# A change to a kernel

A Trainium2 kernel in Tile for eight cores. Each change is traced through the code before it is run; then its result is given, and at the end why.

## The inputs

From the reference program:

~~~python
kernel_name = 'mk_audio_tower_d1_tok_audfeat1024_r4_93ba7c'
~~~

The reference program's inputs, by name, type and shape, before any split over the cores:

~~~text
x: bfloat16 [32, 375, 256]
L0_tok_conv_w: bfloat16 [256, 256, 2]
L0_tok_conv_b: bfloat16 [256]
L0_tok_ln_gamma: bfloat16 [256]
L0_tok_ln_beta: bfloat16 [256]
L0_attn_W_q: bfloat16 [256, 256]
L0_attn_W_k: bfloat16 [256, 256]
L0_attn_W_v: bfloat16 [256, 256]
L0_attn_W_o: bfloat16 [256, 256]
L0_attn_W_down_kv: bfloat16 [256, 64]
L0_attn_W_up_k: bfloat16 [64, 256]
L0_attn_W_up_v: bfloat16 [64, 256]
L0_ffn_gate_w: bfloat16 [16, 256]
L0_ffn_Wg: bfloat16 [16, 1024, 256]
L0_ffn_Wu: bfloat16 [16, 1024, 256]
L0_ffn_Wd: bfloat16 [16, 256, 1024]
L0_ffn_Sg: bfloat16 [512, 256]
L0_ffn_Su: bfloat16 [512, 256]
L0_ffn_Sd: bfloat16 [256, 512]
~~~

## The kernel

This version passes the check below.

~~~python
from contextlib import ExitStack
from concourse import mybir
import concourse.bass as bass
from concourse.masks import make_identity
from concourse.kernels.custom_comms.mesh import tile_mesh_einops_device
BF = mybir.dt.bfloat16
F16 = mybir.dt.float16
F32 = mybir.dt.float32
I32 = mybir.dt.int32
AF = mybir.ActivationFunctionType
AL = mybir.AluOpType
AX = mybir.AxisListType
SH = ("core_a", "core_b", "hbm")
G8 = [list(range(8))]
NB, T, D = 4, 188, 256
N = NB * T
CAP = 752
TS = [128] * 5 + [112]
EPS = 1e-5
ROW = 288
ITERS = 11
def input_shard_spec():
    return {
        "x": (SH, None, None),
        "L0_ffn_Wg": (SH, None, None),
        "L0_ffn_Wu": (SH, None, None),
        "L0_ffn_Wd": (SH, None, None),
    }
def kernel(tc, ins, outs):
    nc = tc.nc
    ins = {k: v[tuple(slice(None) for _ in v.shape)] for k, v in ins.items()}
    out = outs[0][:, :, :]
    PE, V, S, P = nc.tensor, nc.vector, nc.scalar, nc.gpsimd
    x = ins["x"]
    table = nc.dram_tensor("tok_table", [8 * 768, ROW // 2], I32)
    dense = nc.dram_tensor("dense_eo", [8 * 768, D], BF)
    fin = nc.dram_tensor("fin_all", [8 * 768, D], BF)
    with tc.sbuf_pool(name="cst", bufs=1) as cst, tc.sbuf_pool(name="wts", bufs=1) as wts:
        S.preload_act_table_set("natural_log_exp_and_others")
        wrm = cst.tile([128, 512], BF, name="wrm")
        V.memset(wrm[:], 0.0)
        identf = cst.tile([128, 128], F32, name="identf")
        make_identity(nc, identf[:])
        ident = cst.tile([128, 128], BF, name="ident")
        V.tensor_copy(ident[:], identf[:])
        halfI = cst.tile([128, 128], BF, name="halfI")
        V.tensor_scalar(halfI[:], identf[:], 0.5, None, AL.mult)
        ones1 = cst.tile([1, 128], BF, name="ones1")
        V.memset(ones1[:], 1.0)
        epsT = cst.tile([128, 1], F32, name="epsT")
        V.memset(epsT[:], EPS)
        def load_nat(name, src, a, w, eng):
            t = wts.tile([128, a, w], BF, name=name)
            eng.dma_start(out=t[:], in_=src.rearrange("(a p) w -> p a w", p=128))
            return t
        h2 = cst.tile([128, 6, D], F32, name="h2")
        xtab_i = cst.tile([128, 6, ROW // 2], I32, name="xtab")
        P.memset(xtab_i[:, 5, :], 0)
        xtab = xtab_i[:].bitcast(BF)
        xnT = cst.tile([128, 2, 768], BF, name="xnT")
        h2T = cst.tile([128, 2, 768], F32, name="h2T")
        rs2 = cst.tile([128, 6], F32, name="rs2")
        gwT = cst.tile([128, 2, 16], F32, name="gwT")
        scw = cst.tile([128, 94], F32, name="scw")
        recvs = [cst.tile([128, 8, 3, D], BF, name=f"recv{c}") for c in range(2)]
        evs = [cst.tile([128, 8, 3, D], BF, name=f"ev{c}") for c in range(2)]
        ress = [cst.tile([128, 3, D], BF, name=f"res{c}") for c in range(2)]
        bones = cst.tile([128, 128], BF, name="bones")
        tri = cst.tile([128, 128], BF, name="tri")
        iot = cst.tile([128, 768], F16, name="iot")
        sval = cst.tile([128, 6], F32, name="sval")
        ones94 = cst.tile([128, 94], BF, name="ones94")
        kv = cst.tile([128, 3], F32, name="kv")
        rc_i = cst.tile([128, 3], I32, name="rc_i")
        with tc.sbuf_pool(name="pa", bufs=1) as pa, tc.sbuf_pool(name="pw", bufs=3) as pw, \
                tc.psum_pool(name="psA", bufs=1) as ps, ExitStack() as early:
            pe = early.enter_context(tc.sbuf_pool(name="pe", bufs=1))
            def sm_():
                return ps.tile([128, 512], F32, name="s", bufs=4)
            def mm():
                return ps.tile([128, 512], F32, name="m", bufs=3)
            def mb():
                return ps.tile([128, 1024], BF, name="m", bufs=3)
            def om():
                return ps.tile([128, 512], F32, name="o", bufs=1)
            fac = pa.tile([128, 192], BF, name="fac")
            facf = pa.tile([128, 192], F32, name="facf")
            P.iota(facf[:], pattern=[[1, 192]], base=-128, channel_multiplier=0, allow_small_or_imprecise_dtypes=True)
            S.activation(facf[:], facf[:], AF.Abs)
            S.activation(fac[:], facf[:], AF.Exp, scale=-0.01)
            dec = pa.tile([128, 2, T], F32, name="dec")
            for i in range(2):
                if i == 0:
                    P.iota(dec[:, 0, :], pattern=[[-1, T]], base=0, channel_multiplier=1, allow_small_or_imprecise_dtypes=True)
                else:
                    for hf in range(2):
                        P.iota(dec[64 * hf:64 * hf + 64, 1, :], pattern=[[-1, T]], base=128, channel_multiplier=1, allow_small_or_imprecise_dtypes=True)
            S.activation(dec[:], dec[:], AF.Abs)
            S.activation(dec[:], dec[:], AF.Exp, scale=-0.01)
            cw = pe.tile([128, 2, 512], BF, name="cw")
            nc.sync.dma_start(out=cw[:], in_=ins["L0_tok_conv_w"].rearrange("(a p) i k -> p a (i k)", p=128))
            xt = pe.tile([128, 6, 512], BF, name="xt")
            for t in (1, 2, 4, 5):
                V.memset(xt[:, t, 256:512], 0.0)
            xf = x.rearrange("b t d -> (b t d)")
            vec3 = pe.tile([1, 3, 256], BF, name="vec3")
            for b in range(NB):
                g0 = b * T
                segs = []
                g = g0
                while g < g0 + T - 1:
                    e = min(g0 + T - 1, (g // 128 + 1) * 128)
                    segs.append((g, e))
                    g = e
                for (s, e) in segs:
                    off = b * 375 * 256 + (s - g0) * 512
                    nc.sync.dma_start(
                        out=xt[s % 128:s % 128 + (e - s), s // 128, :],
                        in_=xf[off:off + (e - s) * 512].rearrange("(p f) -> p f", f=512),
                    )
                if b == 0:
                    for i, nme in enumerate(("L0_tok_conv_b", "L0_tok_ln_gamma", "L0_tok_ln_beta")):
                        nc.sync.dma_start(out=vec3[:, i, :], in_=ins[nme].rearrange("(p f) -> p f", p=1))
                l = g0 + T - 1
                off = b * 375 * 256 + 187 * 512
                P.dma_start(
                    out=xt[l % 128:l % 128 + 1, l // 128, 0:256],
                    in_=xf[off:off + 256].rearrange("(p f) -> p f", f=256),
                )
            wk = load_nat("wk", ins["L0_attn_W_k"], 2, 256, nc.sync)
            wv = load_nat("wv", ins["L0_attn_W_v"], 2, 256, nc.sync)
            wdn = load_nat("wdn", ins["L0_attn_W_down_kv"], 2, 64, nc.sync)
            wup = wts.tile([64, 2, 256], BF, name="wup")
            nc.sync.dma_start(out=wup[:, 0, :], in_=ins["L0_attn_W_up_k"])
            nc.sync.dma_start(out=wup[:, 1, :], in_=ins["L0_attn_W_up_v"])
            wq = load_nat("wq", ins["L0_attn_W_q"], 2, 256, nc.sync)
            wo = load_nat("wo", ins["L0_attn_W_o"], 2, 256, nc.sync)
            gw = wts.tile([16, 256], BF, name="gw")
            nc.sync.dma_start(out=gw[:], in_=ins["L0_ffn_gate_w"])
            sg = load_nat("sg", ins["L0_ffn_Sg"], 4, 256, nc.sync)
            su = load_nat("su", ins["L0_ffn_Su"], 4, 256, nc.sync)
            sd = load_nat("sd", ins["L0_ffn_Sd"], 2, 512, nc.sync)
            wge, wue, wde = [], [], []
            for e in range(2):
                wge.append(load_nat(f"wge{e}", ins["L0_ffn_Wg"][e], 8, 256, nc.sync))
                wue.append(load_nat(f"wue{e}", ins["L0_ffn_Wu"][e], 8, 256, nc.sync))
                wde.append(load_nat(f"wde{e}", ins["L0_ffn_Wd"][e], 2, 1024, nc.sync))
            onesk = pa.tile([128, 2], F32, name="onesk")
            V.memset(onesk[:, 0:1], 1.0)
            P.memset(onesk[:, 1:2], 1.0)
            for hf in range(2):
                P.affine_select(out=onesk[64 * hf:64 * hf + 64, 1:2], in_=onesk[64 * hf:64 * hf + 64, 1:2], pattern=[[0, 1]],
                                compare_op=AL.is_ge, fill=0.0, base=59, channel_multiplier=-1)
            zT = pa.tile([128, 2, NB, 192], BF, name="zT")
            P.memset(zT[:, :, :, 188:192], 0.0)
            VA = []
            for b in range(NB):
                va = pa.tile([128, 16, 17], BF, name=f"va{b}")
                vb = pa.tile([128, 8, 2, 17], BF, name=f"vb{b}")
                P.memset(va[:, :, 16:17], 1.0)
                V.memset(vb[:], 0.0)
                for hf in range(2):
                    r = slice(64 * hf, 64 * hf + 64)
                    P.tensor_copy(vb[r, :, hf, 16:17], onesk[r, 1:2].unsqueeze(1).broadcast_to([64, 8, 1]))
                VA.append((va, vb))
            rcall = pa.tile([128, NB, 2, 2, 8], F32, name="rcall")
            P.memset(rcall[:], 1.0)
            lgp = pa.tile([128, 6, 16], F32, name="lgp")
            P.memset(lgp[:, 5, :], 0.0)
            wc = pe.tile([128, 4, 256], BF, name="wc")
            gb = pe.tile([128, 512], F32, name="gb")
            wkv = pe.tile([128, 2, 256], BF, name="wkv")
            wkvT = pe.tile([128, 2, 256], BF, name="wkvT")
            wlT = pe.tile([64, 256], BF, name="wlT")
            wqp = pe.tile([128, 2, 4, 4, 32], BF, name="wqp")
            wkp = pe.tile([128, 2, 4, 4, 32], BF, name="wkp")
            V.memset(wqp[:], 0.0)
            V.memset(wkp[:], 0.0)
            wvp = pa.tile([128, 2, 256], BF, name="wvp")
            gwf = pa.tile([16, 256], F32, name="gwf")
            gsum = pa.tile([16, 1], F32, name="gsum")
            gm = pa.tile([16, 1], F32, name="gm")
            xT = pe.tile([128, 6, 4, 128], BF, name="xT")
            def warm(k):
                w_ = sm_()
                for _ in range(k):
                    PE.matmul(w_[:], lhsT=wrm[:, 0:128], rhs=wrm[:], start=True, stop=True)
            def cw_tr():
                pt = mb()
                for k in range(2):
                    for ih in range(2):
                        for ot in range(2):
                            kt = k * 2 + ih
                            PE.transpose(
                                pt[:, kt * 256 + ot * 128: kt * 256 + ot * 128 + 128],
                                cw[:, ot, bass.ds(ih * 256 + k, 128, step=2)],
                                ident[:],
                            )
                S.copy(wc[:].rearrange("p a b -> p (a b)"), pt[:])
            def gb_mm():
                pg = mm()
                PE.matmul(pg[:], lhsT=ones1[:], rhs=vec3[:, 1:3, :].rearrange("p a b -> p (a b)"), start=True, stop=True)
                S.copy(gb[:], pg[:])
            def comp1():
                V.tensor_tensor(wkv[:], wk[:], wv[:], AL.add)
                pt = mb()
                for it in range(2):
                    for mt in range(2):
                        PE.transpose(pt[:, mt * 256 + it * 128: mt * 256 + it * 128 + 128],
                                     wkv[:, it, mt * 128:mt * 128 + 128], ident[:])
                S.copy(wkvT[:].rearrange("p a b -> p (a b)"), pt[:, 0:512])
            def comp2():
                pl = mm()
                for mt in range(2):
                    PE.matmul(pl[0:64, 0:256], lhsT=wdn[:, mt, :], rhs=wkvT[:, mt, :], start=(mt == 0), stop=(mt == 1))
                S.copy(wlT[:], pl[0:64, 0:256])
            def comp3():
                for it in range(2):
                    V.tensor_copy(wqp[:, it, :, :, 0:16], wq[:, it, :].rearrange("p (g j d) -> p g j d", g=4, j=4))
                    pk = mm()
                    for i in range(2):
                        PE.matmul(pk[:, i * 256:(i + 1) * 256], lhsT=wlT[:, it * 128:it * 128 + 128], rhs=wup[:, i, :], start=True, stop=True)
                    V.tensor_copy(wkp[:, it, :, :, 0:16], pk[:, 0:256].rearrange("p (g j d) -> p g j d", g=4, j=4))
                    S.copy(wvp[:, it, :], pk[:, 256:512])
            def gate_w():
                V.tensor_scalar(gwf[:], gw[:], 1.0, None, AL.mult, AL.add, accum_out=gsum[:])
                V.tensor_scalar(gm[:], gsum[:], 1.0 / 256, None, AL.mult)
                V.tensor_scalar(gwf[:], gwf[:], gm[:], None, AL.subtract)
                pgt = mm()
                for i in range(2):
                    PE.transpose(pgt[:, i * 16:(i + 1) * 16], gwf[:, i * 128:(i + 1) * 128], identf[0:16, 0:16])
                V.tensor_copy(gwT[:].rearrange("p a b -> p (a b)"), pgt[:, 0:32])
            def x_tr(t):
                n = TS[t]
                pt = ps.tile([128, 1024], BF, name="s", bufs=4)
                for kt in range(4):
                    PE.transpose(pt[:, kt * 128:kt * 128 + n], xt[0:n, t, kt * 128:kt * 128 + 128], ident[0:n, 0:n])
                src = pt[:, 0:512].rearrange("p (b c) -> p b c", b=4)[:, :, 0:n]
                if t % 2:
                    S.copy(xT[:, t, :, 0:n], src)
                else:
                    V.tensor_copy(xT[:, t, :, 0:n], src)
            h = pa.tile([128, 6, D], F32, name="h")
            z = pa.tile([128, 6, D], BF, name="z")
            def stats(src, n, rs):
                st = pw.tile([128, 6], F32, name="st", bufs=6)
                ag = pw.tile([128, 2], F32, name="ag", bufs=6)
                lv = pw.tile([128, 1], F32, name="lv", bufs=6)
                V.bn_stats(st[0:n], src)
                V.bn_aggr(ag[0:n], st[0:n])
                S.activation(lv[0:n], ag[0:n, 1:2], AF.Ln, bias=epsT[0:n])
                S.activation(rs, lv[0:n], AF.Exp, scale=-0.5)
                return ag
            rsT = pa.tile([128, 2, 6], F32, name="rsT")
            def tok_conv(t, pc):
                n = TS[t]
                PE.matmul(pc[0:n, 0:256], lhsT=ones1[:, 0:n], rhs=vec3[:, 0, :], start=True, stop=False, skip_group_check=True)
                for kt in range(4):
                    ih = kt % 2
                    PE.matmul(pc[0:n, 0:256], lhsT=xT[:, t, kt, 0:n], rhs=wc[:, kt, :], start=False, stop=False, skip_group_check=True)
                    PE.matmul(pc[0:n, ih * 128:ih * 128 + 128], lhsT=xT[:, t, kt, 0:n], rhs=halfI[:], start=False, stop=(kt == 3), skip_group_check=True)
            def tok_z(t):
                n = TS[t]
                pz = mb()
                for i in range(2):
                    PE.transpose(pz[:, i * 128:i * 128 + n], z[0:n, t, i * 128:i * 128 + 128], ident[0:n, 0:n])
                g = t * 128
                while g < t * 128 + n:
                    b = g // T
                    e = min(t * 128 + n, (b + 1) * T)
                    S.copy(zT[:, :, b, g - b * T:e - b * T],
                           pz[:, 0:256].rearrange("p (i c) -> p i c", i=2)[:, :, g - t * 128:e - t * 128])
                    g = e
            def tok(*grp):
                pcs, ags = {}, {}
                for t in grp:
                    pcs[t] = sm_()[:, 0:256]
                    tok_conv(t, pcs[t])
                for t in grp:
                    ags[t] = stats(pcs[t][0:TS[t]], TS[t], rsT[0:TS[t], 0, t:t + 1])
                for t in grp:
                    n = TS[t]
                    V.scalar_tensor_tensor(h[0:n, t, :], pcs[t][0:n], ags[t][0:n, 0:1], gb[0:n, 0:256], AL.subtract, AL.mult)
                for t in grp:
                    n = TS[t]
                    V.scalar_tensor_tensor(h[0:n, t, :], h[0:n, t, :], rsT[0:n, 0, t:t + 1], gb[0:n, 256:512], AL.mult, AL.add)
                for t in grp:
                    ags[t] = stats(h[0:TS[t], t, :], TS[t], rsT[0:TS[t], 1, t:t + 1])
                for t in grp:
                    n = TS[t]
                    V.tensor_scalar(z[0:n, t, :], h[0:n, t, :], ags[t][0:n, 0:1], rsT[0:n, 1, t:t + 1], AL.subtract, AL.mult)
            def zero_fill():
                zero = cst.tile([128, 1536], BF, name="zero")
                P.tensor_scalar(zero[:], xT[:, 0:3, :, :].rearrange("p a b c -> p (a b c)"), 0.0, None, AL.mult)
                for i in range(8):
                    nc.sync.dma_start(
                        out=dense[i * 768:(i + 1) * 768, :].rearrange("(p a) d -> p (a d)", p=128),
                        in_=zero[:],
                    )
            def index_consts():
                P.memset(bones[:], 0.0)
                P.memset(bones[0:64, 0:64], 1.0)
                P.memset(bones[64:128, 64:128], 1.0)
                P.affine_select(out=tri[:], in_=bones[:], pattern=[[1, 128]], compare_op=AL.is_gt, fill=0.0, base=0, channel_multiplier=-1)
                P.iota(iot[:], pattern=[[1, 768]], base=0, channel_multiplier=0, allow_small_or_imprecise_dtypes=True)
                P.iota(sval[:], pattern=[[128, 6]], base=0, channel_multiplier=1, allow_small_or_imprecise_dtypes=True)
                P.memset(ones94[:], 1.0)
                P.iota(kv[:], pattern=[[1, 3]], base=1, channel_multiplier=0, allow_small_or_imprecise_dtypes=True)
                P.iota(rc_i[:, 0:1], pattern=[[0, 1]], base=0, channel_multiplier=1)
                V.tensor_scalar(rc_i[:, 1:2], rc_i[:, 0:1], 3, 7, AL.logical_shift_right, AL.bitwise_and)
                V.tensor_scalar(rc_i[:, 2:3], rc_i[:, 0:1], 7, None, AL.bitwise_and)
            oT = pa.tile([128, 2, N], BF, name="oT")
            QT, KT, Q2, K2 = [], [], [], []
            for b in range(NB):
                QT.append(pa.tile([128, 4, T], BF, name=f"qt{b}"))
                KT.append(pa.tile([128, 4, 192], BF, name=f"kt{b}"))
                Q2.append(pa.tile([128, 4, T], BF, name=f"q2{b}"))
                K2.append(pa.tile([128, 4, 192], BF, name=f"k2{b}"))
            def qk(b, gp):
                gs = slice(gp * 2, gp * 2 + 2)
                pq, pk = mm(), mm()
                for gi in range(2):
                    g = gp * 2 + gi
                    for i in range(2):
                        PE.matmul(pq[:, gi * T:(gi + 1) * T], lhsT=wqp[:, i, g, :, :].rearrange("p j d -> p (j d)"), rhs=zT[:, i, b, 0:T], start=(i == 0), stop=(i == 1))
                S.copy(QT[b][:, gs, :].rearrange("p a b -> p (a b)"), pq[:, 0:2 * T])
                for gi in range(2):
                    g = gp * 2 + gi
                    for i in range(2):
                        PE.matmul(pk[:, gi * 192:(gi + 1) * 192], lhsT=wkp[:, i, g, :, :].rearrange("p j d -> p (j d)"), rhs=zT[:, i, b, :], start=(i == 0), stop=(i == 1))
                V.tensor_copy(KT[b][:, gs, :].rearrange("p a b -> p (a b)"), pk[:, 0:384])
                P.tensor_tensor(Q2[b][:, gs, :], QT[b][:, gs, :], fac[:, 0:T].unsqueeze(1).broadcast_to([128, 2, T]), AL.mult)
                P.tensor_tensor(K2[b][:, gs, :], KT[b][:, gs, :], fac[:].unsqueeze(1).broadcast_to([128, 2, 192]), AL.mult)
            def vproj(b):
                va, vb = VA[b]
                pv = mm()
                for i in range(2):
                    PE.matmul(pv[:, 0:256], lhsT=zT[:, i, b, 0:128], rhs=wvp[:, i, :], start=(i == 0), stop=(i == 1))
                for hf in range(2):
                    for i in range(2):
                        PE.matmul(pv[64 * hf:64 * hf + 64, 256:512], lhsT=zT[:, i, b, 128:192], rhs=wvp[:, i, :], start=(i == 0), stop=(i == 1), skip_group_check=True)
                S.copy(va[:, :, 0:16], pv[:, 0:256].rearrange("p (h d) -> p h d", h=16))
                for hf in range(2):
                    r = slice(64 * hf, 64 * hf + 64)
                    (V.tensor_copy if hf else S.copy)(vb[r, :, hf, 0:16], pv[r, 256:512].rearrange("p (m f d) -> p m f d", m=8, f=2)[:, :, hf, :])
            def score(b, hh, u):
                qt, kt_, q2, k2 = QT[b], KT[b], Q2[b], K2[b]
                su_ = [sm_(), sm_()]
                near = [(kt_, qt, 0, 128), (k2, q2, 128, T)] if u < 2 else [(kt_, qt, 128, T), (k2, q2, 0, 128)]
                for (kk, qq, q0, q1) in near:
                    for gi in range(2):
                        g = hh * 2 + gi
                        c = gi * T
                        for bank in range(2):
                            if u < 2:
                                r = slice(32 * (u * 2 + bank), 32 * (u * 2 + bank) + 32)
                                PE.matmul(su_[bank][:, c + q0:c + q1], lhsT=kk[r, g, 0:128], rhs=qq[r, g, q0:q1], start=True, stop=True, skip_group_check=True)
                            else:
                                for hf in range(2):
                                    r = slice(32 * (bank * 2 + hf), 32 * (bank * 2 + hf) + 32)
                                    PE.matmul(su_[bank][64 * hf:64 * hf + 64, c + q0:c + q1], lhsT=kk[r, g, 128:192], rhs=qq[r, g, q0:q1], start=True, stop=True, skip_group_check=True)
                q0, q1 = (0, 128) if u < 2 else (128, T)
                pe_ = pw.tile([128, 4, T], BF, name=f"pp{u}")
                for bank in range(2):
                    sv = su_[bank][:, 0:2 * T].rearrange("p (b q) -> p b q", b=2)[:, :, q0:q1]
                    V.tensor_tensor(sv, sv, dec[:, u // 2, q0:q1].unsqueeze(1).broadcast_to([128, 2, q1 - q0]), AL.mult)
                    S.activation(pe_[:, 2 * bank:2 * bank + 2, :].rearrange("p a q -> p (a q)"), su_[bank][:, 0:2 * T], AF.Exp, scale=1.0 / 16)
                return pe_
            def pv_mm(b, hh, Pt, o, gi):
                va, vb = VA[b]
                g = hh * 2 + gi
                for m in range(2):
                    for (qi, q0, q1) in ((0, 0, 128), (1, 128, T)):
                        n = q1 - q0
                        c0 = qi * 136 + (gi * 4 + 2 * m) * 17
                        PE.matmul(o[0:n, c0:c0 + 34], lhsT=Pt[2][:, m * 2 + gi, q0:q1], rhs=vb[:, g * 2 + m, :, :].rearrange("p f d -> p (f d)"), start=True, stop=False, skip_group_check=True)
                        for f in range(2):
                            PE.matmul(o[0:n, c0 + 17 * f:c0 + 17 * f + 17], lhsT=Pt[m][:, f * 2 + gi, q0:q1], rhs=va[:, g * 4 + 2 * m + f, :], start=False, stop=True, skip_group_check=True)
            def pv_norm(b, hh, o):
                on = pw.tile([128, 2, 128], BF, name="on")
                for (qi, n) in ((0, 128), (1, 60)):
                    V.reciprocal(rcall[0:n, b, hh, qi, :], o[0:n, qi * 136:qi * 136 + 136].rearrange("p (h d) -> p h d", d=17)[:, :, 16])
                for (qi, n) in ((0, 128), (1, 60)):
                    ov = o[0:n, qi * 136:qi * 136 + 136].rearrange("p (h d) -> p h d", d=17)
                    V.tensor_tensor(on[0:n, qi, :].rearrange("p (h d) -> p h d", d=16), ov[:, :, 0:16],
                                    rcall[0:n, b, hh, qi, :].unsqueeze(2).broadcast_to([n, 8, 16]), AL.mult)
                return on
            def pv_tr(b, hh, on):
                pt = mb()
                for (qi, n) in ((0, 128), (1, 60)):
                    PE.transpose(pt[:, qi * 128:qi * 128 + n], on[0:n, qi, :], ident[0:n, 0:n])
                S.copy(oT[:, hh, b * T:(b + 1) * T], pt[:, 0:T])
            agp = {}
            def post_a(t):
                n = TS[t]
                pw_ = mm()
                for i in range(2):
                    PE.matmul(pw_[0:n, 0:256], lhsT=oT[:, i, t * 128:t * 128 + n], rhs=wo[:, i, :], start=(i == 0), stop=(i == 1))
                V.tensor_tensor(h2[0:n, t, :], pw_[0:n, 0:256], h[0:n, t, :], AL.add)
                agp[t] = stats(h2[0:n, t, :], n, rs2[0:n, t:t + 1])
            phs = {}
            def post_b1(t):
                n = TS[t]
                phs[t] = ph = mm()
                for i in range(2):
                    PE.transpose(ph[:, i * 128:i * 128 + n], h2[0:n, t, i * 128:i * 128 + 128], identf[0:n, 0:n])
                S.copy(h2T[:, :, t * 128:t * 128 + n], ph[:, 0:256].rearrange("p (i c) -> p i c", i=2)[:, :, 0:n])
            def post_b2(t):
                n = TS[t]
                ph = phs[t]
                for i in range(2):
                    PE.matmul(ph[0:n, 256:272], lhsT=h2T[:, i, t * 128:t * 128 + n], rhs=gwT[:, i, :], start=(i == 0), stop=(i == 1))
                V.tensor_scalar(lgp[0:n, t, :], ph[0:n, 256:272], rs2[0:n, t:t + 1], None, AL.mult)
            def post_xn(t):
                n = TS[t]
                V.tensor_scalar(xtab[0:n, t, 0:256], h2[0:n, t, :], agp[t][0:n, 0:1], rs2[0:n, t:t + 1], AL.subtract, AL.mult)
            def post_c(t):
                n = TS[t]
                pt = mb()
                for i in range(2):
                    PE.transpose(pt[:, i * 128:i * 128 + n], xtab[0:n, t, i * 128:i * 128 + 128], ident[0:n, 0:n])
                S.copy(xnT[:, :, t * 128:t * 128 + n], pt[:, 0:256].rearrange("p (i c) -> p i c", i=2)[:, :, 0:n])
            mx = pa.tile([128, 6], F32, name="mx")
            sm = pa.tile([128, 6], F32, name="sm")
            wt = pa.tile([128, 6, 16], F32, name="wt")
            wtT = pa.tile([16, N], F32, name="wtT")
            def gate(t0, t1):
                nt = t1 - t0
                V.tensor_reduce(mx[:, t0:t1], lgp[:, t0:t1, :], AX.X, AL.max)
                V.tensor_tensor(wt[:, t0:t1, :], lgp[:, t0:t1, :], mx[:, t0:t1].unsqueeze(2).broadcast_to([128, nt, 16]), AL.subtract)
                S.activation(wt[:, t0:t1, :], wt[:, t0:t1, :], AF.Exp)
                V.tensor_reduce(sm[:, t0:t1], wt[:, t0:t1, :], AX.X, AL.add)
                V.reciprocal(sm[:, t0:t1], sm[:, t0:t1])
                V.tensor_tensor(wt[:, t0:t1, :], wt[:, t0:t1, :], sm[:, t0:t1].unsqueeze(2).broadcast_to([128, nt, 16]), AL.mult)
                pt = mm()
                w = 0
                for t in range(t0, t1):
                    n = TS[t]
                    PE.transpose(pt[0:16, w:w + n], wt[0:n, t, :], identf[0:n, 0:n])
                    w += n
                S.copy(wtT[:, t0 * 128:t0 * 128 + w], pt[0:16, 0:w])
                P.tensor_copy(xtab[:, t0:t1, 256:288].bitcast(F32), wt[:, t0:t1, :])
            def L(f, *a):
                return lambda: f(*a)
            fill = {
                (0, 0): [[L(tok, 3)], [L(qk, 1, 0)], []],
                (0, 1): [[L(tok_z, 3), L(tok, 4)], [L(qk, 1, 1)], [L(vproj, 1)]],
                (1, 0): [[L(tok_z, 4), L(tok, 5)], [L(qk, 2, 0)], []],
                (1, 1): [[L(post_a, 0)], [L(tok_z, 5), L(post_b1, 0)], [L(qk, 2, 1), L(post_b2, 0), L(post_xn, 0)]],
                (2, 0): [[L(vproj, 2)], [L(post_c, 0)], []],
                (2, 1): [[L(qk, 3, 0)], [L(post_a, 1)], [L(post_b1, 1)]],
                (3, 0): [[L(post_b2, 1), L(post_xn, 1), L(qk, 3, 1)], [L(vproj, 3)], [L(post_c, 1)]],
                (3, 1): [[L(post_a, 2), L(post_a, 3)], [L(post_b1, 2)], [L(post_b1, 3)]],
            }
            with tc.manual_schedule(engines={mybir.EngineType.PE}):
                warm(8)
                cw_tr()
                x_tr(0)
                warm(4)
                x_tr(1)
                x_tr(2)
                gb_mm()
                tok(0, 1)
                comp1()
                tok(2)
                x_tr(3)
                warm(2)
                comp2()
                x_tr(4)
                x_tr(5)
                warm(2)
                comp3()
                warm(4)
                tok_z(0)
                tok_z(1)
                warm(1)
                qk(0, 0)
                warm(2)
                tok_z(2)
                qk(0, 1)
                vproj(0)
                gate_w()
                zero_fill()
                index_consts()
                prev = None
                for b in range(NB):
                    for hh in range(2):
                        f = fill[(b, hh)]
                        Pt = [score(b, hh, 0)]
                        if prev:
                            o = om()
                            pv_mm(*prev, o, 0)
                        for x_ in f[0]:
                            x_()
                        Pt.append(score(b, hh, 1))
                        if prev:
                            pv_mm(*prev, o, 1)
                            on = pv_norm(prev[0], prev[1], o)
                        for x_ in f[1]:
                            x_()
                        Pt.append(score(b, hh, 2))
                        if prev:
                            pv_tr(prev[0], prev[1], on)
                        for x_ in f[2]:
                            x_()
                        prev = (b, hh, Pt)
                o = om()
                pv_mm(*prev, o, 0)
                pv_mm(*prev, o, 1)
                on = pv_norm(prev[0], prev[1], o)
                post_b2(2)
                post_b2(3)
                pv_tr(prev[0], prev[1], on)
                post_xn(2)
                post_xn(3)
                post_a(4)
                post_a(5)
                gate(0, 4)
                post_c(2)
                post_b1(4)
                post_b1(5)
                post_c(3)
                post_b2(4)
                post_b2(5)
                gate(4, 6)
                post_xn(4)
                post_xn(5)
            early.close()
            bad = pa.tile([128, 2], BF, name="bad")
            scrf = pa.tile([128, 2, 128], BF, name="scrf")
            rcf = rcall[:].rearrange("p b x q h -> p (b x q h)")
            V.tensor_scalar(scrf[:, 0, :], rcf, 1e-25, None, AL.is_ge, AL.add, accum_out=bad[:, 0:1])
            V.tensor_scalar(scrf[:, 1, :], rcf, 1e25, None, AL.is_le, AL.add, accum_out=bad[:, 1:2])
            onec = pa.tile([128, 1], BF, name="onec")
            P.memset(onec[:], 1.0)
            pf = mm()
            PE.matmul(pf[0:1, 0:2], lhsT=onec[:], rhs=bad[:], start=True, stop=True)
            fl = pa.tile([1, 4], F32, name="fl")
            V.tensor_scalar(fl[:, 0:2], pf[0:1, 0:2], 128 * 128 - 0.5, None, AL.is_ge, AL.add, accum_out=fl[:, 2:3])
            fli = pa.tile([1, 1], I32, name="fli")
            V.tensor_copy(fli[:], fl[:, 2:3])
            ok = nc.values_load(fli[0:1, 0:1], engines=(mybir.EngineType.Pool, mybir.EngineType.Activation, mybir.EngineType.PE, mybir.EngineType.DVE))
            with tc.If(ok < 2):
                with tc.sbuf_pool(name="px", bufs=1) as px:
                    for b in range(NB):
                        va, vb = VA[b]
                        for (qi, q0, n) in ((0, 0, 128), (1, 128, 60)):
                            sx = px.tile([128, 16, T], F32, name="sx")
                            for hp in range(8):
                                p1 = mm()
                                for k in range(2):
                                    hd = hp * 2 + k
                                    g, jj = hd // 4, hd % 4
                                    r = slice(32 * jj, 32 * jj + 16)
                                    PE.matmul(p1[0:n, k * T:(k + 1) * T], lhsT=QT[b][r, g, q0:q0 + n], rhs=KT[b][r, g, 0:T], start=True, stop=True, skip_group_check=True)
                                V.tensor_tensor(sx[0:n, hp * 2:hp * 2 + 2, :], p1[0:n, 0:2 * T].rearrange("p (a k) -> p a k", a=2),
                                                dec[0:n, qi, :].unsqueeze(1).broadcast_to([n, 2, T]), AL.mult)
                            xm = px.tile([128, 3, 16], F32, name="xm")
                            V.tensor_reduce(xm[0:n, 0, :], sx[0:n], AX.X, AL.max)
                            V.tensor_tensor(sx[0:n], sx[0:n], xm[0:n, 0, :].unsqueeze(2).broadcast_to([n, 16, T]), AL.subtract)
                            xp = px.tile([128, 16, T], BF, name="xp")
                            S.activation(xp[0:n], sx[0:n], AF.Exp, scale=1.0 / 16)
                            V.tensor_reduce(xm[0:n, 1, :], xp[0:n], AX.X, AL.add)
                            V.reciprocal(xm[0:n, 2, :], xm[0:n, 1, :])
                            pT = px.tile([128, 16, 128], BF, name="pT")
                            pB = px.tile([128, 8, 128], BF, name="pB")
                            for q in range(2):
                                p2 = mb()
                                for k in range(8):
                                    PE.transpose(p2[:, k * 128:k * 128 + n], xp[0:n, q * 8 + k, 0:128], ident[0:n, 0:n])
                                S.copy(pT[:, q * 8:q * 8 + 8, 0:n], p2[:].rearrange("p (k c) -> p k c", k=8)[:, :, 0:n])
                            p3 = mb()
                            for f in range(2):
                                for m in range(8):
                                    PE.transpose(p3[64 * f:64 * f + 60, m * 128:m * 128 + n], xp[0:n, m * 2 + f, 128:T], ident[0:n, 0:n])
                            for f in range(2):
                                S.copy(pB[64 * f:64 * f + 60, :, 0:n], p3[64 * f:64 * f + 60, :].rearrange("p (k c) -> p k c", k=8)[:, :, 0:n])
                            p4 = mm()
                            for hd in range(16):
                                m, f = hd // 2, hd % 2
                                PE.matmul(p4[0:n, hd * 16:hd * 16 + 16], lhsT=pT[:, hd, 0:n], rhs=va[:, hd, 0:16], start=True, stop=False, skip_group_check=True)
                                PE.matmul(p4[0:n, hd * 16:hd * 16 + 16], lhsT=pB[64 * f:64 * f + 60, m, 0:n], rhs=vb[64 * f:64 * f + 60, m, f, 0:16], start=False, stop=True, skip_group_check=True)
                            xo = px.tile([128, 256], BF, name="xo")
                            V.tensor_tensor(xo[0:n].rearrange("p (h d) -> p h d", d=16), p4[0:n, 0:256].rearrange("p (h d) -> p h d", d=16),
                                            xm[0:n, 2, :].unsqueeze(2).broadcast_to([n, 16, 16]), AL.mult)
                            p5 = mb()
                            for i in range(2):
                                PE.transpose(p5[:, i * 128:i * 128 + n], xo[0:n, i * 128:i * 128 + 128], ident[0:n, 0:n])
                            S.copy(oT[:, :, b * T + q0:b * T + q0 + n], p5[:, 0:256].rearrange("p (i q) -> p i q", i=2)[:, :, 0:n])
                    for t in range(6):
                        post_a(t)
                        post_b1(t)
                        post_b2(t)
                        post_xn(t)
                        if t < 4:
                            post_c(t)
                    gate(0, 3)
                    gate(3, 6)
            tile_mesh_einops_device(
                tc, scw[:], wtT[:],
                rearrange="R (S e) (c t) -> S (e R c) t", sizes=dict(e=2, c=8),
                replica_groups=G8, strict_dest=True, stream="a",
            )
            for t in (4, 5):
                post_c(t)
            tile_mesh_einops_device(
                tc, table[:, :].rearrange("(r t p) f -> r t p f", r=8, t=6), xtab_i[:],
                repeat="R p t f -> S R t p f", replica_groups=G8, stream="b",
            )
        with tc.sbuf_pool(name="pb", bufs=1) as pb, tc.sbuf_pool(name="pq", bufs=3) as pq, \
                tc.psum_pool(name="psB", bufs=1, reuse_waits="tile") as ps:
            def mm():
                return ps.tile([128, 512], F32, name="m", bufs=8)
            def mb():
                return ps.tile([128, 1024], BF, name="m", bufs=8)
            units = []
            def tr(name, src, ka, kb):
                dst = pb.tile([128, kb, ka * 128], BF, name=name)
                per = 8 // ka
                def unit(b0):
                    pt = mb()
                    for bb in range(per):
                        for a in range(ka):
                            PE.transpose(pt[:, (bb * ka + a) * 128:(bb * ka + a + 1) * 128], src[:, a, (b0 + bb) * 128:(b0 + bb + 1) * 128], ident[:])
                    S.copy(dst[:, b0:b0 + per, :].rearrange("p a b -> p (a b)"), pt[:])
                for b0 in range(0, kb, per):
                    units.append(lambda b0=b0: unit(b0))
                return dst
            wT = []
            for e in range(2):
                wT.append((tr(f"wgT{e}", wge[e], 8, 2), tr(f"wuT{e}", wue[e], 8, 2), tr(f"wdT{e}", wde[e], 2, 8)))
            sgT = tr("sgT", sg, 4, 2)
            suT = tr("suT", su, 4, 2)
            sdT = tr("sdT", sd, 2, 4)
            def glu(name, gT, uT, xTr, ni):
                hT = pb.tile([128, ni, CAP], BF, name=name)
                for i in range(ni):
                    for c in range(2):
                        pg, pu = mm(), mm()
                        for (pp, ww) in ((pg, gT), (pu, uT)):
                            for k in range(2):
                                PE.matmul(pp[:, 0:376], lhsT=ww[:, k, i * 128:i * 128 + 128], rhs=xTr[:, k, c * 376:c * 376 + 376], start=(k == 0), stop=(k == 1))
                        gg = pq.tile([128, 376], BF, name="gg")
                        S.activation(gg[:], pg[:, 0:376], AF.Gelu)
                        V.tensor_tensor(hT[:, i, c * 376:c * 376 + 376], pu[:, 0:376], gg[:], AL.mult)
                return hT
            gdum = pb.tile([128, 1], F32, name="gdum")
            S.activation(gdum[:], scw[:, 0:1], AF.Gelu)
            with tc.manual_schedule(engines={mybir.EngineType.PE}):
                lo = pb.tile([128, 1], F32, name="lo")
                cand = pb.tile([128, 3], F32, name="cand")
                V.memset(lo[:], 0.0)
                V.tensor_scalar(cand[:], kv[:], 0.25, None, AL.mult)
                units.pop(0)()
                units.pop(0)()
                for it in range(ITERS):
                    step = 0.25 ** (it + 1)
                    cnt = pq.tile([128, 3], BF, name="cnt")
                    for k in range(3):
                        scr = pq.tile([128, 94], BF, name="scr")
                        V.tensor_scalar(scr[:], scw[:], cand[:, k:k + 1], None, AL.is_ge, AL.add, accum_out=cnt[:, k:k + 1])
                    pc = mm()
                    PE.matmul(pc[:, 0:3], lhsT=bones[:], rhs=cnt[:], start=True, stop=True)
                    if it < ITERS - 1:
                        units.pop(0)()
                    base = pq.tile([128, 3], F32, name="base")
                    V.tensor_scalar(base[:], kv[:], step * 0.25, lo[:], AL.mult, AL.add)
                    nn = pq.tile([128, 1], F32, name="nn")
                    sc3 = pq.tile([128, 3], F32, name="sc3")
                    V.tensor_scalar(sc3[:], pc[:, 0:3], CAP - 0.5, None, AL.is_ge, AL.add, accum_out=nn[:])
                    if it + 1 < ITERS:
                        ncand = pq.tile([128, 3], F32, name="cand2")
                        V.scalar_tensor_tensor(ncand[:], nn[:].broadcast_to([128, 3]), step, base[:], AL.mult, AL.add)
                        cand = ncand
                    nlo = pq.tile([128, 1], F32, name="lo2")
                    V.scalar_tensor_tensor(nlo[:], nn[:], step, lo[:], AL.mult, AL.add)
                    lo = nlo
                cum = pb.tile([128, 94], F32, name="cum")
                cumt = pb.tile([128, 94], F32, name="cumt")
                gt = pb.tile([128, 94], BF, name="gt")
                ge = pb.tile([128, 94], BF, name="ge")
                sel = pb.tile([128, 94], BF, name="sel")
                tt = pb.tile([128, 94], BF, name="tt")
                cgt = pb.tile([128, 2], BF, name="cgt")
                hi = pb.tile([128, 1], F32, name="hi")
                V.tensor_scalar(hi[:], lo[:], 0.25 ** ITERS, None, AL.add)
                V.tensor_scalar(gt[:], scw[:], hi[:], None, AL.is_ge, AL.add, accum_out=cgt[:, 0:1])
                V.tensor_scalar(ge[:], scw[:], lo[:], None, AL.is_ge)
                V.tensor_tensor(tt[:], ge[:], gt[:], AL.subtract)
                V.tensor_tensor_scan(cumt[:], ones94[:], tt[:], 0.0, AL.mult, AL.add)
                V.tensor_copy(cgt[:, 1:2], cumt[:, 93:94])
                pq_ = mm()
                PE.matmul(pq_[:, 0:1], lhsT=bones[:], rhs=cgt[:, 0:1], start=True, stop=False, skip_group_check=True)
                PE.matmul(pq_[:, 0:1], lhsT=tri[:], rhs=cgt[:, 1:2], start=False, stop=True, skip_group_check=True)
                quota = pb.tile([128, 1], F32, name="quota")
                V.tensor_scalar(quota[:], pq_[:, 0:1], -1.0, CAP + 0.5, AL.mult, AL.add)
                V.scalar_tensor_tensor(tt[:], cumt[:], quota[:], tt[:], AL.is_le, AL.mult)
                V.tensor_tensor(sel[:], gt[:], tt[:], AL.add)
                V.tensor_tensor_scan(cum[:], ones94[:], sel[:], 0.0, AL.mult, AL.add)
                cntb = pb.tile([128, 1], BF, name="cntb")
                V.tensor_copy(cntb[:], cum[:, 93:94])
                po = mm()
                PE.matmul(po[:, 0:1], lhsT=tri[:], rhs=cntb[:], start=True, stop=True)
                off = pb.tile([128, 1], F32, name="off")
                end = pb.tile([128, 1], F32, name="end")
                Gx = pb.tile([128, 96], F16, name="Gx")
                Gn = pb.tile([128, 96], F16, name="Gn")
                A1 = pb.tile([128, 768], F16, name="A1")
                A2 = pb.tile([128, 768], F16, name="A2")
                V.tensor_copy(Gx[:, 94:96], rc_i[:, 1:3])
                V.tensor_copy(off[:], po[:, 0:1])
                V.tensor_scalar(end[:], cum[:, 93:94], off[:], None, AL.add)
                V.tensor_scalar(A1[:, 0:384], iot[:, 0:384], off[:], None, AL.is_ge)
                V.tensor_scalar(Gx[:, 0:94], cum[:], off[:], None, AL.add)
                V.tensor_scalar(Gn[:], Gx[:], -1.0, None, AL.mult)
                V.tensor_scalar(A2[:, 0:384], iot[:, 0:384], end[:], None, AL.is_ge)
                idx = {}
                xg_i = pb.tile([128, 12, ROW // 2], I32, name="xg")
                xg = xg_i[:].bitcast(BF)
                for e in range(2):
                    q = slice(64 * e, 64 * e + 64)
                    for hf in range(2):
                        pj = mm()
                        for c in range(3):
                            cc = hf * 3 + c
                            PE.matmul(pj[:, c * 96:(c + 1) * 96], lhsT=A1[q, cc * 128:cc * 128 + 128], rhs=Gx[q, :], start=True, stop=False, skip_group_check=True)
                            PE.matmul(pj[:, c * 96:(c + 1) * 96], lhsT=A2[q, cc * 128:cc * 128 + 128], rhs=Gn[q, :], start=False, stop=True, skip_group_check=True)
                        if units:
                            units.pop(0)()
                        pjv = pj[:, 0:288].rearrange("p (c j) -> p c j", c=3)
                        cmp = pq.tile([128, 3, 94], BF, name="cmp")
                        jj = pq.tile([128, 3], F32, name="jj")
                        rcb = pq.tile([128, 3, 2], F32, name="rcb")
                        ix = pb.tile([128, 3], I32, name=f"ix{e}{hf}")
                        V.tensor_tensor(cmp[:], pjv[:, :, 0:94], sval[:, hf * 3:hf * 3 + 3].unsqueeze(2).broadcast_to([128, 3, 94]), AL.is_le)
                        V.tensor_copy(rcb[:], pjv[:, :, 94:96])
                        V.tensor_reduce(jj[:], cmp[:], AX.X, AL.add)
                        V.scalar_tensor_tensor(jj[:], rcb[:, :, 0], 768.0, jj[:], AL.mult, AL.add)
                        V.scalar_tensor_tensor(ix[:], rcb[:, :, 1], 94.0, jj[:], AL.mult, AL.add)
                        if (e, hf) == (0, 0):
                            V.tensor_scalar(A1[:, 384:768], iot[:, 384:768], off[:], None, AL.is_ge)
                            V.tensor_scalar(A2[:, 384:768], iot[:, 384:768], end[:], None, AL.is_ge)
                        for c in range(3):
                            n = TS[hf * 3 + c]
                            i = e * 6 + hf * 3 + c
                            idx[i] = ix[0:n, c:c + 1]
                            P.indirect_dma_start(
                                out=xg_i[0:n, i, :], out_offset=None, in_=table[:, :],
                                in_offset=bass.IndirectOffsetOnAxis(ap=idx[i], axis=0),
                            )
            pid = V.partition_id()
            scat = []
            wsl = pb.tile([128, 12], F32, name="wsl")
            eo = pb.tile([128, 12, D], BF, name="eo")
            for e in range(2):
                gT, uT, dT = wT[e]
                xgT = pb.tile([128, 2, 768], BF, name=f"xgT{e}")
                for c3 in range(2):
                    pt = mb()
                    for c in range(3):
                        i = e * 6 + c3 * 3 + c
                        n = TS[c3 * 3 + c]
                        for k in range(2):
                            PE.transpose(pt[:, k * 384 + c * 128:k * 384 + c * 128 + n], xg[0:n, i, k * 128:k * 128 + 128], ident[0:n, 0:n])
                    w = 384 if c3 == 0 else 368
                    S.copy(xgT[:, :, c3 * 384:c3 * 384 + w], pt[:, 0:768].rearrange("p (k c) -> p k c", k=2)[:, :, 0:w])
                hE = glu("hE", gT, uT, xgT, 8)
                for (t0, t1, n) in ((0, 5, 128), (5, 6, 112)):
                    V.tensor_copy(wsl[0:n, e * 6 + t0:e * 6 + t1],
                                  xg[0:n, e * 6 + t0:e * 6 + t1, 256:288].bitcast(F32)[:, :, bass.ds(pid * 2 + e, 1)].rearrange("p t o -> p (t o)"))
                for c in range(6):
                    n = TS[c]
                    i = e * 6 + c
                    pd = mm()
                    for k in range(8):
                        PE.matmul(pd[0:n, 0:256], lhsT=hE[:, k, c * 128:c * 128 + n], rhs=dT[:, k, :], start=(k == 0), stop=(k == 7))
                    S.activation(eo[0:n, i, :], pd[0:n, 0:256], AF.Copy, scale=wsl[0:n, i:i + 1])
                    si = P.indirect_dma_start(
                        out=dense[:, :], out_offset=bass.IndirectOffsetOnAxis(ap=idx[i], axis=0),
                        in_=eo[0:n, i, :], in_offset=None,
                        compute_op=AL.bypass if e == 0 else AL.add,
                    )
                    for prev in scat[e * 6:]:
                        tc.declare_no_dep(si.ins, prev.ins, reason="different rows")
                    scat.append(si)
            hS = glu("hS", sgT, suT, xnT, 4)
            for t in range(6):
                n = TS[t]
                pd = mm()
                for i in range(4):
                    PE.matmul(pd[0:n, 0:256], lhsT=hS[:, i, t * 128:t * 128 + n], rhs=sdT[:, i, :], start=(i == 0), stop=(i == 3))
                V.tensor_tensor(h2[0:n, t, :], pd[0:n, 0:256], h2[0:n, t, :], AL.add)
            P.memset(ress[1][:, 2, :], 0.0)
            dv = dense[:, :].rearrange("(s t p) d -> s t p d", s=8, t=6)
            for c in range(2):
                with tc.collective(replica_groups=G8, shared_outs=[recvs[c][:]], sems=1, stream=f"a{c}") as cc:
                    (rs_,) = cc.sems
                    cc.remote_dma_broadcast_einops(recvs[c][:], dv[:, 3 * c:3 * c + 3, :, :], remote_sem=rs_, rearrange="R S t p d -> S p R t d")
                    snd = [i for i in nc.cur_bb.bb.instructions if "RemoteDMABroadcast" in type(i).__name__][-1]
                    for si in scat:
                        tc.add_manual_dep(snd, si.ins.name, mybir.DependencyInfo(mybir.DependencyClass.Sync, mybir.DependencyReason.DATA), reason="scattered rows")
                    cc.wait_inc(rs_, 16, acquire=[recvs[c][:]])
            of = out.rearrange("b t d -> (b t) d").rearrange("(r n) d -> r n d", r=8)
            for c in range(2):
                for t in range(3 * c, 3 * c + 3):
                    n = TS[t]
                    pr = mm()
                    for r in range(8):
                        PE.matmul(pr[0:n, 0:256], lhsT=ident[0:n, 0:n], rhs=recvs[c][0:n, r, t - 3 * c, :], start=(r == 0), stop=(r == 7))
                    V.tensor_tensor(ress[c][0:n, t - 3 * c, :], pr[0:n, 0:256], h2[0:n, t, :], AL.add)
                tile_mesh_einops_device(
                    tc, evs[c][:], ress[c][:],
                    repeat="R p t d -> S p R t d", replica_groups=G8, stream=f"b{c}",
                )
                for r in range(8):
                    eng = nc.sync if r % 2 else S
                    k = 3 if c == 0 else 2
                    eng.dma_start(out=of[r, 384 * c:384 * c + 128 * k, :].rearrange("(t p) d -> p t d", p=128), in_=evs[c][:, r, 0:k, :])
                    if c == 1:
                        eng.dma_start(out=of[r, 640:752, :], in_=evs[c][0:112, r, 2, :])
~~~

## The check

Each version is built for the chip and then run in the instruction-level simulator with its race detector on. The run must end, and the outputs must be finite and agree with the reference within bounds. A version can fail by a data race, a semaphore race, a deadlock, NaN or inf, wrong values, a read of memory that it has not written, or a refusal by the build. The simulator fills memory that was never written with NaN and refuses most reads of bytes that still belong to an earlier tile. Tile gives a tile its slot at its first write; tiles of one tag take their slots in the order in which the code first writes them, while other ready work may be reordered; a deadlock over slots is found when the kernel is built.

## Change 1, to the kernel above

~~~diff
--- before.py
+++ after.py
@@ -540,7 +540,7 @@
             fli = pa.tile([1, 1], I32, name="fli")
             V.tensor_copy(fli[:], fl[:, 2:3])
             ok = nc.values_load(fli[0:1, 0:1], engines=(mybir.EngineType.Pool, mybir.EngineType.Activation, mybir.EngineType.PE, mybir.EngineType.DVE))
-            with tc.If(ok < 2):
+            with tc.If(ok < 3):
                 with tc.sbuf_pool(name="px", bufs=1) as px:
                     for b in range(NB):
                         va, vb = VA[b]
~~~

### Trace

1. The diff has one hunk. `with tc.If(ok < 2):` becomes `with tc.If(ok < 3):`. It alters the condition guarding the exact-softmax fallback. Touched when taken, among others: pool `px` (tags `sx`, `xm`, `xp`, `pT`, `pB`, `xo`), PSUM tag `m` of `psA`, `oT`, then `h2`, `rs2`, `h2T`, `lgp`, `xtab`, `xnT`, `wt`, `wtT`.

2. What values can `ok` take? `V.tensor_scalar(fl[:, 0:2], pf[0:1, 0:2], 128 * 128 - 0.5, None, AL.is_ge, AL.add, accum_out=fl[:, 2:3])` gives two flags, each 0 or 1, and their sum. So `fl[:, 2:3]` is 0, 1 or 2, and `ok` likewise. Before, the block ran for 0 and 1; now 2 < 3 is also true, so it always runs. The passing version with good data gives 2: `rcall` has 4*2*2*8 = 128 columns, 128 partitions, memset to 1.0, so 16384 elements each inside [1e-25, 1e25] exceed 16383.5. The block was skipped there and is now executed.

3. Is the fallback then correct on its own? Scores: `QT[b][r, g, ...]` with `r = slice(32 * jj, 32 * jj + 16)`, K=16 rows; `wqp` packs head g*4+j at rows 32j..32j+15. hd//4 = g, hd%4 = jj. Row starts 0, 32, 64, 96 are legal. Output `p1[0:n, k*188:(k+1)*188]`, 376 columns fp32 = 1504 bytes, within one bank. `start=True` on both halves clears bits only, and neither accumulates.

4. PE row tiles: k=0 and k=1 use different row tiles (jj 0 and 1, or 2 and 3) writing one bank, `p1`. The PSUM page of the Trainium skill says different row tiles may not access the same bank at once. Is this a collision? In the main path, `score` places u*2+bank in separate banks, with gi repeating the same row group in each bank, which is deliberate avoidance for u < 2. For u=2, the two hf in one bank use different row tiles but different output partitions 0-63 and 64-127, different quadrants. In the fallback, `p1` gets row tile 32*jj of K=16 and then the next one, both writing partitions 0..n-1 of one bank. That is the pattern the skill describes as raising an error on hardware, and Tile orders two TensorE instructions by queue only.

5. Does the rest of the fallback share that pattern? `p4`: for each hd, a K=128 matmul then a K=60 matmul at row 0 or row 64 into the same bank. The K=128 matmul spans all rows, so it overlaps each neighbour's row groups. `pv_mm` writes only K=128. For f=0, rows 0-63, then the next K=128 spans everything. Consecutive small ones are always separated by a full one. So only `p1` has adjacent disjoint row tiles.

6. Are bytes written? `KT[b][r, g, 0:T]` and `QT` are fully written by `qk`. `dec[0:n, qi, :]`: for qi=1, n=60, partitions written 0-63 by hf=0 with base 128. Correct |q-k| by symmetry. `pB` rows 64f..64f+59 are written and read alike. `vb[64f:64f+60, m, f, 0:16]` is written from `pv`, value head m*2+f. `p3` output to partitions 64f of 60 rows, transpose of n×60. `pT` columns 0:n. All read areas are written.

7. Values: softmax of sx/16 with max subtracted before the scale, matching exp(sv/16). The sum is over 188 keys from `xp`, and normalisation follows. `oT` columns b*188+q0. Heads: `xo` column hd*16+d; transposed i=0..1, matching `hh` = head//8. Agrees with the main path.

8. Post: `post_a` recomputes `h2` from `h`, live in `pa`. `post_c(t)` for t<4, then 4 and 5 after. `gate(0,3)` and `gate(3,6)`: `wtT[:, 384:...]` width 368, up to 752. `lgp[:, 5]` rows 112-127 remain 0. The stats tags have 6 buffers with `agp[t]` used at once. Finite.

9. Space: `px` takes sx 12032, xm 192, xp 6016, pT 4096, pB 2048, xo 512 bytes, about 24.9 KB after `early.close()`. It was allocated in the passing build too, so nothing grows. `bufs=1` slot reuse is sequential: sx is last read by the Exp before the next write.

10. Does the simulator treat step 4 as a bank conflict? The two `p1` matmuls write disjoint columns 0-187 and 188-375; the skill describes the hazard on silicon, while whether the race detector models it is not shown. TensorE matmuls complete in program order by the same skill.

11. Forecast: the fallback computes the same function and should stay within bounds; the riskiest access is the pair of `p1` writes from neighbouring row tiles, closed only by TensorE's in-order PSUM writes and disjoint columns. A bank conflict is the main residual risk.

Verdict before the run: it passes the check (chance of passing: 66 in 100).

### Result

The version failed with a data race.

~~~text
concourse.bass_interp.WorkerRaceCondition: Worker process crashed during simulation: 1 (exit code 1), 2 (exit code 1), 3 (exit code 1), 4 (exit code 1), 5 (exit code 1), 6 (exit code 1), 7 (exit code 1), 8 (exit code 1)
Worker 1 raised bass_rust.PsumBankConflict: PSUM bank conflict (core 0): PE WRITE(m_1638) and the earlier PE WRITE(m_1638) both use PSUM bank 4, partitions 0-31, and nothing orders them: the earlier instruction is PE instruction #1444 and engine PE is only synchronized with PE instructions through #1442. PSUM collision: two Tensor Engine matmuls from different row tiles (stationary operands at SBUF partitions 0 and 32, tiling mode 32x128) write the same PSUM bank quadrant (partitions 0-127 and 0-127) without ordering. The PE array runs different row tiles of one tiling mode concurrently; on tr [cut]
Prior Instruction I-1639 :  PE Matmult out=[dt.float32@m_1638_set:[[512, 128], [1, 188]]] in=[dt.bfloat16@kt0_271_set:[[768, 16], [1, 188]], dt.bfloat16@qt0_270_set:[[752, 16], [1, 128]]] start_tensor_calc=True stop_tensor_calc=True tile_size=(32, 128) tile_position=(0, 0) ldweights=False  layer=timed_kernel
Current Instruction I-1640 :  PE Matmult out=[dt.float32@m_1638_set+188:[[512, 128], [1, 188]]] in=[dt.bfloat16@kt0_271_set+24576:[[768, 16], [1, 188]], dt.bfloat16@qt0_270_set+24064:[[752, 16], [1, 128]]] start_tensor_calc=True stop_tensor_calc=True tile_size=(32, 128) tile_position=(32, 0) ldweights=False  update:S[PE_88]+=2 layer=timed_kernel
Prior Instruction Traceback:
File "kernel.py", line 555, in kernel
PE.matmul(p1[0:n, k * T:(k + 1) * T], lhsT=QT[b][r, g, q0:q0 + n], rhs=KT[b][r, g, 0:T], start=True, stop=True, skip_group_check=True)
Current Instruction Traceback:
File
~~~

## Trying a fix

Step 4 found it: `I-1639` and `I-1640` are the `k` = 0 and 1 matmuls into `m_1638`, bank 4, at `tile_position` (0, 0) and (32, 0). The always-taken arm exposes them. Each head needs its own PSUM tile, because disjoint columns and queue order do not suffice.

~~~diff
--- before.py
+++ after.py
@@ -548,12 +548,11 @@
                             sx = px.tile([128, 16, T], F32, name="sx")
                             for hp in range(8):
-                                p1 = mm()
                                 for k in range(2):
+                                    p1 = mm()
                                     hd = hp * 2 + k
                                     g, jj = hd // 4, hd % 4
                                     r = slice(32 * jj, 32 * jj + 16)
-                                    PE.matmul(p1[0:n, k * T:(k + 1) * T], lhsT=QT[b][r, g, q0:q0 + n], rhs=KT[b][r, g, 0:T], start=True, stop=True, skip_group_check=True)
-                                V.tensor_tensor(sx[0:n, hp * 2:hp * 2 + 2, :], p1[0:n, 0:2 * T].rearrange("p (a k) -> p a k", a=2),
-                                                dec[0:n, qi, :].unsqueeze(1).broadcast_to([n, 2, T]), AL.mult)
+                                    PE.matmul(p1[0:n, 0:T], lhsT=QT[b][r, g, q0:q0 + n], rhs=KT[b][r, g, 0:T], start=True, stop=True, skip_group_check=True)
+                                    V.tensor_tensor(sx[0:n, hd, :], p1[0:n, 0:T], dec[0:n, qi, :], AL.mult)
                             xm = px.tile([128, 3, 16], F32, name="xm")
                             V.tensor_reduce(xm[0:n, 0, :], sx[0:n], AX.X, AL.max)
~~~

Neighbouring heads now write separate banks; a bank of tag `m` returns after three heads, once its Vector read has ended. Tag `m` keeps 3 slots and no space is added. The main risk is `p4`: its 60-row matmuls start at partitions 0 and 64 in one bank, with a 128-row matmul between them. The message speaks of row tiles of one tiling mode, so that full-height matmul likely orders them. Values outside the main path's rounding are a smaller risk. Chance of passing: 80 in 100.

The patched version failed with a data race.

~~~text
concourse.bass_interp.WorkerRaceCondition: Worker process crashed during simulation: 1 (exit code 1), 2 (exit code 1), 3 (exit code 1), 4 (exit code 1), 5 (exit code 1), 6 (exit code 1), 7 (exit code 1), 8 (exit code 1)
Worker 1 raised bass_rust.PsumBankConflict: PSUM bank conflict (core 0): PE WRITE(m_1734) and the earlier PE WRITE(m_1734) both use PSUM bank 5, partitions 0-31, and nothing orders them: the earlier instruction is PE instruction #1542 and engine PE is only synchronized with PE instructions through #1538. PSUM collision: two Tensor Engine matmuls from different row tiles (stationary operands at SBUF partitions 0 and 64, tiling mode 64x128) write the same PSUM bank quadrant (partitions 0-127 and 0-127) without ordering. The PE array runs different row tiles of one tiling mode concurrently; on tr [cut]
[cut]
~~~

### A second try, on top of the first

The run shows that the `p1` fault is gone and a second one, which it hid, now shows. The message names `m_1734`, bank 5, mode 64x128 and start partitions 0 and 64. In the fallback only `p4` fits: `pB[64 * f:64 * f + 60, ...]` starts at 0 for even `hd` and 64 for odd. The earlier write, #1542, is likely the even head's; PE is synchronized only through #1538. So step 5's full-height matmul in between does not count as order for the race detector, and the first forecast erred there too. The rest is cut. A repair must keep every matmul into `p4` on one row tile. `vb[:, m, f, :]` is zero in the other half, so all 128 rows of `pB` can be used, as `pv_mm` does. Rows 60 to 63 and 124 to 127 of `pB` are never written, so the tile is first zeroed.

~~~diff
--- before.py
+++ after.py
@@ -564,4 +564,5 @@
                             pT = px.tile([128, 16, 128], BF, name="pT")
                             pB = px.tile([128, 8, 128], BF, name="pB")
+                            V.memset(pB[:], 0.0)
                             for q in range(2):
                                 p2 = mb()
@@ -579,5 +580,5 @@
                                 m, f = hd // 2, hd % 2
                                 PE.matmul(p4[0:n, hd * 16:hd * 16 + 16], lhsT=pT[:, hd, 0:n], rhs=va[:, hd, 0:16], start=True, stop=False, skip_group_check=True)
-                                PE.matmul(p4[0:n, hd * 16:hd * 16 + 16], lhsT=pB[64 * f:64 * f + 60, m, 0:n], rhs=vb[64 * f:64 * f + 60, m, f, 0:16], start=False, stop=True, skip_group_check=True)
+                                PE.matmul(p4[0:n, hd * 16:hd * 16 + 16], lhsT=pB[:, m, 0:n], rhs=vb[:, m, f, 0:16], start=False, stop=True, skip_group_check=True)
                             xo = px.tile([128, 256], BF, name="xo")
                             V.tensor_tensor(xo[0:n].rearrange("p (h d) -> p h d", d=16), p4[0:n, 0:256].rearrange("p (h d) -> p h d", d=16),
~~~

Every `p4` matmul now spans 128 rows from partition 0, so no two row tiles meet in its bank. The added products are finite numbers times zero: the other half of `vb` is zeroed, and the padding rows of `pB` are too. No tile is added. In `p2`, `p3` and `p5` the input operands start at partition 0. What remains is a fault after `p4`, in the recomputed gate or the rounding of values, and that risk is moderate. Chance of passing: 84 in 100.

The patched version passed the check.

The patched version passes, which confirms that separate banks for neighbouring heads in `p1` and full-height operands for `p4` cure both faults; it was not run on a chip. The tries said that each head of `p1` needs its own PSUM tile and that every matmul into `p4` must keep to one row tile; both are stricter than the rule, since a wait between the row tiles would also do, and for `p4` so would a PSUM tile per head. That the second message meant `p4`, and #1542 the even head, was inferred without a traceback. `p4` gives up its 60-row operands for one row tile, and `p1` its two-head Vector operation for separate banks. The always-taken fallback stays. The printed code shows no third place, and the `p4` hunks were not run without the `p1` hunks.

## Why change 1 failed

The PSUM page of the Trainium skill gives the rule: different row tiles of one tiling mode may not write one bank and quadrant together, and software must order them. Before the change nothing met it, because `ok` was 2 on this data and `ok < 2` skipped the arm; at most 2, it always satisfies `ok < 3`.

The arm broke the rule twice. In `p1` the neighbours follow one another directly. In `p4` the 60-row operands alternate between partitions 0 and 64, and each even-odd pair has a full-height matmul between the two. That matmul did not count as order: the race detector still found the pair unordered, and queue order is all that Tile adds. Matmuls of one tiling mode that write the same bank and quadrant need either the same row tile or a wait or an explicit drain between them.

The `p1` fault is real on a chip: the same page reports error 1004 from different row tiles of one mode at four or more fp32 columns, and the `p1` matmuls write 188. The `p4` ones write 16, but whether a chip raises the error there, with a full-height matmul in between, is not shown by these runs.

The trace in hindsight. Step 4 found the `p1` pair and the rule, and rightly said that this is the pattern that raises an error on hardware, but drew no verdict from it. Step 11 was the wrong step. Step 10's "TensorE matmuls complete in program order by the same skill" is what the skill states, but step 11 took that order, with the disjoint columns, to close the pair. The rule on row tiles holds in spite of that order, and it concerns the bank and quadrant, not the columns. Doubt whether the race detector models the rule was a poor ground for a pass. The contrast with `score`, which keeps one row tile per bank when u < 2, was noted in step 4 and not acted on.

Step 5 assumed that a full-height matmul between the two `p4` row tiles is enough. The first failing run stopped at `p1` and did not test it; the run of the first try did, and refuted it, although that try's forecast had leaned on the same belief. Only the patched version, with both places mended, passed. Step 2 reached the always-true branch correctly.

To carry over. When a change makes a dormant branch run, check each pair of matmuls into one PSUM tile, not only adjacent ones, for different row tiles of one tiling mode with overlapping output quadrants and no wait or explicit drain between them; TensorE queue order, disjoint columns and a full-height matmul in between do not order that pair for the race detector.
